# A change to a kernel

A Trainium2 kernel in Tile. Each change is traced through the code before it is run; then its result is given, and at the end why.

## The reference

~~~python
import numpy as np
import jax
import jax.numpy as jnp
def _softmax(x, axis=-1):
    return jax.nn.softmax(x, axis=axis)
def _gelu(x):
    return jax.nn.gelu(x, approximate=True)
def _silu(x):
    return jax.nn.silu(x)
def _sigmoid(x):
    return jax.nn.sigmoid(x)
def _layernorm(x, axis=-1, eps=1e-05):
    m = jnp.mean(x, axis=axis, keepdims=True)
    v = jnp.var(x, axis=axis, keepdims=True)
    return (x - m) / jnp.sqrt(v + eps)
def _scatter_add(tgt, idx, src, axis=0):
    return tgt.at[idx].add(src)
def _segment_sum(src, seg, n):
    return jax.ops.segment_sum(src, seg, n)
kernel_name = 'mk_recurrent_d1_jaxref_r8_0623eb'
def setup_inputs(seed: int=0):
    np.random.seed(seed)
    _w = jnp.asarray
    def _L0_attn_setup():
        import jax, jax.numpy as jnp
        import numpy as np
        B, S, H = (8, 128, 128)
        HEADS = 8
        HD = H // HEADS
        LAMBDA_INIT = 0.8
        LN_EPS = 1e-05
        key = jax.random.key(seed)
        ks = jax.random.split(key, 16)
        xavier = float(np.sqrt(6.0 / (H + H)))
        inp = {'hidden_states': jax.random.normal(ks[0], (B, S, H), dtype=jnp.float32), 'Wq': jax.random.uniform(ks[1], (H, H), jnp.float32, -xavier, xavier), 'bq': jnp.zeros((H,), jnp.float32), 'Wk': jax.random.uniform(ks[2], (H, H), jnp.float32, -xavier, xavier), 'bk': jnp.zeros((H,), jnp.float32), 'Wv': jax.random.uniform(ks[3], (H, H), jnp.float32, -xavier, xavier), 'bv': jnp.zeros((H,), jnp.float32), 'Wo': jax.random.uniform(ks[4], (H, H), jnp.float32, -xavier, xavier), 'bo': jnp.zeros((H,), jnp.float32), 'lambda_q1': 0.02 * jax.random.normal(ks[5], (HD,), jnp.float32), 'lambda_k1': 0.02 * jax.random.normal(ks[6], (HD,), jnp.float32), 'lambda_q2': 0.02 * jax.random.normal(ks[7], (HD,), jnp.float32), 'lambda_k2': 0.02 * jax.random.normal(ks[8], (HD,), jnp.float32), 'ln_w': jnp.ones((H,), jnp.float32), 'ln_b': jnp.zeros((H,), jnp.float32)}
        return inp
    _L0_attn_in = _L0_attn_setup()
    def _L0_ffn_setup():
        import jax, jax.numpy as jnp
        import numpy as np
        HIDDEN = 128
        NUM_EXPERTS = 8
        TOP_K = 2
        B, S = (2, 256)
        key = jax.random.key(seed)
        k1, k2, k3, k4, k5 = jax.random.split(key, 5)
        d, dff, E = (HIDDEN, 4 * HIDDEN, NUM_EXPERTS)
        x = jax.random.normal(k1, (B, S, d), dtype=jnp.float32)
        W1 = jax.random.normal(k2, (E, d, dff), dtype=jnp.float32) * (1.0 / np.sqrt(d))
        b1 = jax.random.normal(k3, (E, dff), dtype=jnp.float32) * 0.01
        W2 = jax.random.normal(k4, (E, dff, d), dtype=jnp.float32) * (1.0 / np.sqrt(dff))
        b2 = jax.random.normal(k5, (E, d), dtype=jnp.float32) * 0.01
        return {'x': x, 'W1': W1, 'b1': b1, 'W2': W2, 'b2': b2}
    _L0_ffn_in = _L0_ffn_setup()
    _d = {'L0_attn_hidden_states': _L0_attn_in['hidden_states'], 'L0_attn_Wq': _L0_attn_in['Wq'], 'L0_attn_bq': _L0_attn_in['bq'], 'L0_attn_Wk': _L0_attn_in['Wk'], 'L0_attn_bk': _L0_attn_in['bk'], 'L0_attn_Wv': _L0_attn_in['Wv'], 'L0_attn_bv': _L0_attn_in['bv'], 'L0_attn_Wo': _L0_attn_in['Wo'], 'L0_attn_bo': _L0_attn_in['bo'], 'L0_attn_lambda_q1': _L0_attn_in['lambda_q1'], 'L0_attn_lambda_k1': _L0_attn_in['lambda_k1'], 'L0_attn_lambda_q2': _L0_attn_in['lambda_q2'], 'L0_attn_lambda_k2': _L0_attn_in['lambda_k2'], 'L0_attn_ln_w': _L0_attn_in['ln_w'], 'L0_attn_ln_b': _L0_attn_in['ln_b'], 'L0_ffn_W1': _L0_ffn_in['W1'], 'L0_ffn_b1': _L0_ffn_in['b1'], 'L0_ffn_W2': _L0_ffn_in['W2'], 'L0_ffn_b2': _L0_ffn_in['b2']}
    _x0 = _d['L0_attn_hidden_states']
    _d['L0_attn_hidden_states'] = jax.random.normal(jax.random.fold_in(jax.random.key(seed), 1), (8, 512, 128), dtype=_x0.dtype)
    del _x0
    return _d
def reference(L0_attn_hidden_states, L0_attn_Wq, L0_attn_bq, L0_attn_Wk, L0_attn_bk, L0_attn_Wv, L0_attn_bv, L0_attn_Wo, L0_attn_bo, L0_attn_lambda_q1, L0_attn_lambda_k1, L0_attn_lambda_q2, L0_attn_lambda_k2, L0_attn_ln_w, L0_attn_ln_b, L0_ffn_W1, L0_ffn_b1, L0_ffn_W2, L0_ffn_b2):
    def _L0_attn_ref(hidden_states, Wq, bq, Wk, bk, Wv, bv, Wo, bo, lambda_q1, lambda_k1, lambda_q2, lambda_k2, ln_w, ln_b):
        import jax, jax.numpy as jnp
        import numpy as np
        B, S, H = (8, 128, 128)
        HEADS = 8
        HD = H // HEADS
        LAMBDA_INIT = 0.8
        LN_EPS = 1e-05
        b, s, h = hidden_states.shape
        q = hidden_states @ Wq + bq
        k = hidden_states @ Wk + bk
        v = hidden_states @ Wv + bv
        q = q.reshape(b, s, HEADS, HD).transpose(0, 2, 1, 3)
        k = k.reshape(b, s, HEADS, HD).transpose(0, 2, 1, 3)
        v = v.reshape(b, s, HEADS, HD).transpose(0, 2, 1, 3)
        scores = jnp.einsum('bhqd,bhkd->bhqk', q, k) / jnp.sqrt(jnp.float32(HD))
        attn = jax.nn.softmax(scores, axis=-1)
        half = HEADS // 2
        v1 = jnp.concatenate([v[:, :half], v[:, :half]], axis=1)
        v2 = jnp.concatenate([v[:, half:], v[:, half:]], axis=1)
        out1 = jnp.einsum('bhqk,bhkd->bhqd', attn, v1)
        out2 = jnp.einsum('bhqk,bhkd->bhqd', attn, v2)
        lam1 = jnp.exp(jnp.sum(lambda_q1 * lambda_k1))
        lam2 = jnp.exp(jnp.sum(lambda_q2 * lambda_k2))
        lam = lam1 - lam2 + LAMBDA_INIT
        attn_out = out1 - lam * out2
        attn_out = attn_out.transpose(0, 2, 1, 3).reshape(b, s, h)
        mu = jnp.mean(attn_out, axis=-1, keepdims=True)
        var = jnp.var(attn_out, axis=-1, keepdims=True)
        normed = (attn_out - mu) / jnp.sqrt(var + LN_EPS) * ln_w + ln_b
        attn_out = (1.0 - LAMBDA_INIT) * normed
        return attn_out @ Wo + bo
    def _L0_ffn_ref(x, W1, b1, W2, b2):
        import jax, jax.numpy as jnp
        import numpy as np
        HIDDEN = 128
        NUM_EXPERTS = 8
        TOP_K = 2
        B, S = (2, 256)
        Bm, Sm, d = x.shape
        E = W1.shape[0]
        x_flat = x.reshape(-1, d)
        h = jnp.mod(x_flat[:, :TOP_K].sum(axis=1).astype(jnp.int32), E)
        sel = jnp.stack([h, jnp.mod(h + 1, E)], axis=1)
        def step(acc, params):
            e, W1e, b1e, W2e, b2e = params
            w = jnp.any(sel == e, axis=1).astype(x.dtype) / TOP_K
            y = jnp.maximum(x_flat @ W1e + b1e, 0.0) @ W2e + b2e
            return (acc + w[:, None] * y, None)
        init = jnp.zeros_like(x_flat)
        out_flat, _ = jax.lax.scan(step, init, (jnp.arange(E), W1, b1, W2, b2))
        return out_flat.reshape(Bm, Sm, d)
    x = L0_attn_hidden_states
    xn = _layernorm(x, axis=-1)
    s = _L0_attn_ref(xn, L0_attn_Wq, L0_attn_bq, L0_attn_Wk, L0_attn_bk, L0_attn_Wv, L0_attn_bv, L0_attn_Wo, L0_attn_bo, L0_attn_lambda_q1, L0_attn_lambda_k1, L0_attn_lambda_q2, L0_attn_lambda_k2, L0_attn_ln_w, L0_attn_ln_b)
    g = _silu(_L0_ffn_ref(xn, L0_ffn_W1, L0_ffn_b1, L0_ffn_W2, L0_ffn_b2))
    x = x + s * g
    return x
_drawn_inputs = setup_inputs
def setup_inputs(seed=0):
    import zlib
    import numpy as np
    out = dict(_drawn_inputs(seed))
    spreads = {'L0_attn_bq': (0.0, 0.8),
     'L0_attn_bk': (0.0, 2.0),
     'L0_attn_bv': (0.0, 0.1),
     'L0_attn_bo': (0.0, 0.301),
     'L0_attn_ln_w': (1.0, 0.6),
     'L0_attn_ln_b': (0.0, 0.8)}
    factors = {'L0_attn_lambda_q1': 64.0,
     'L0_attn_lambda_k1': 45.911,
     'L0_attn_lambda_q2': 64.0,
     'L0_attn_lambda_k2': 64.0,
     'L0_ffn_b1': 42.798,
     'L0_ffn_b2': 31.351}
    for name, (base, spread) in spreads.items():
        noise = np.random.default_rng([zlib.crc32(name.encode()), seed]).standard_normal(out[name].shape)
        drawn = base * np.exp(spread * noise) if base else spread * noise
        out[name] = jnp.asarray(drawn.astype(out[name].dtype))
    for name, factor in factors.items():
        out[name] = (out[name] * factor).astype(out[name].dtype)
    return out
~~~

## The kernel

This version passes the check below. Parts that the changes do not touch are left out, as marked.

~~~python
# ... lines 1 to 5 stand in the diff
from concourse.masks import make_identity
from concourse._compat import with_exitstack
F32 = mybir.dt.float32
F16 = mybir.dt.float16
BF = mybir.dt.bfloat16
I32 = mybir.dt.int32
AF = mybir.ActivationFunctionType
ALU = mybir.AluOpType
AX = mybir.AxisListType
PSUM = bass.MemoryType.PSUM
P = 128
NB = 8
S = 512
D = 128
NH = 8
HD = 16
NJ = 4
NT = NB * NJ
E = 8
FF = 512
NFC = FF // P
EPS = 1e-5
LAMBDA_INIT = 0.8
NU = (NT * P + E * (P - 1)) // P
NUP = 40
# ... lines 31 to 40 stand in the diff
    tc: tile.TileContext,
    x, Wq, bq, Wk, bk, Wv, bv, Wo, bo, lq1, lk1, lq2, lk2, ln_w, ln_b,
# ... lines 43 to 50 stand in the diff
    scr_y = nc.dram_tensor("scr_y", [NU * P, D], F32, kind="Internal").ap()
    scr_e = nc.dram_tensor("scr_e", [E + 1, P, REC], F32, kind="Internal").ap()
    cst = ctx.enter_context(tc.tile_pool(name="cst", bufs=1))
    res = ctx.enter_context(tc.tile_pool(name="res", bufs=1))
    wk2 = ctx.enter_context(tc.tile_pool(name="wk2", bufs=2))
    wk3 = ctx.enter_context(tc.tile_pool(name="wk3", bufs=3))
    epool = ctx.enter_context(tc.tile_pool(name="epool", bufs=8))
    wpool = ctx.enter_context(tc.tile_pool(name="wpool", bufs=3))
    p_sc = ctx.enter_context(tc.tile_pool(name="p_sc", bufs=2, space=PSUM))
    p_mx = ctx.enter_context(tc.tile_pool(name="p_mx", bufs=2, space=PSUM))
    p_av = ctx.enter_context(tc.tile_pool(name="p_av", bufs=1, space=PSUM))
    p_h = ctx.enter_context(tc.tile_pool(name="p_h", bufs=1, space=PSUM))
    p_m = ctx.enter_context(tc.tile_pool(name="p_m", bufs=2, space=PSUM))
    def mtile(name, shape=None, dt=F32):
        return p_m.tile(shape or [P, 512], dt, tag="m", name=name)
    def const(name, shape, dt=F32):
# ... lines 67 to 101 stand in the diff
    nc.vector.tensor_copy(ident16, ident)
    iota_i = const("iota_i", [P, P], I32)
    nc.gpsimd.iota(iota_i, pattern=[[1, P]], base=0, channel_multiplier=0)
    iota_f = const("iota_f", [P, P])
    nc.vector.tensor_copy(iota_f, iota_i)
    iota_b = const("iota_b", [P, P], BF)
    nc.vector.tensor_copy(iota_b, iota_i)
    pid_i = const("pid_i", [P, 1], I32)
    nc.gpsimd.iota(pid_i, pattern=[[0, 1]], base=0, channel_multiplier=1)
    pid_f = const("pid_f", [P, 1])
    nc.vector.tensor_copy(pid_f, pid_i)
    upper = const("upper", [P, P], BF)
    nc.vector.tensor_scalar(upper, iota_f, pid_f, None, op0=ALU.is_gt)
    ones16 = const("ones16", [P, P], BF)
    nc.vector.memset(ones16, 1.0)
    mhalf = const("mhalf", [P, NT])
    nc.gpsimd.memset(mhalf, -0.5)
    wqp = const("wqp", [P, HD, NH])
    wkp = const("wkp", [P, HD, NH])
    nc.vector.tensor_scalar(
        wqp, wq_sb.rearrange("p (h d) -> p d h", d=HD), 0.25, None, op0=ALU.mult
    )
    nc.vector.tensor_copy(wkp, wk_sb.rearrange("p (h d) -> p d h", d=HD))
    wqp = wqp.rearrange("p d h -> p (d h)")
    wkp = wkp.rearrange("p d h -> p (d h)")
    identp = const("identp", [P, HD, NH])
    nc.vector.tensor_copy(identp, ident.rearrange("p (h d) -> p d h", d=HD))
    pb = mtile("ps_b")
    nc.tensor.matmul(
        pb[:, :2], lhsT=identp.rearrange("p d h -> p (d h)"), rhs=qkb, start=True, stop=True
    )
    qkbp = const("qkbp", [P, 2])
    nc.vector.tensor_scalar(qkbp[:, 0:1], pb[:, 0:1], 0.25, None, op0=ALU.mult)
    nc.vector.tensor_copy(qkbp[:, 1:2], pb[:, 1:2])
    lprod = const("lprod", [P, 2, HD])
    for i in range(2):
        nc.vector.tensor_mul(lprod[:, i, :], lam_in[:, 2 * i, :], lam_in[:, 2 * i + 1, :])
    lsum = const("lsum", [P, 2])
    nc.vector.tensor_reduce(lsum, lprod, AX.X, ALU.add)
    lexp = const("lexp", [P, 2])
    nc.scalar.activation(lexp, lsum, AF.Exp)
    nlam = const("nlam", [P, 1])
    nc.vector.tensor_sub(nlam, lexp[:, 1:2], lexp[:, 0:1])
    nc.vector.tensor_scalar(nlam, nlam, LAMBDA_INIT, None, op0=ALU.subtract)
    wvm = const("wvm", [P, D // 2])
    nc.vector.scalar_tensor_tensor(
        wvm, wv_sb[:, D // 2:], nlam, wv_sb[:, :D // 2], op0=ALU.mult, op1=ALU.add
    )
    bvm = const("bvm", [P, D // 2])
    nc.vector.scalar_tensor_tensor(
        bvm, bv_bc[:, D // 2:], nlam, bv_bc[:, :D // 2], op0=ALU.mult, op1=ALU.add
    )
    NST = 3
    qst = [const(f"qst{i}", [P, NH, S], BF) for i in range(NST)]
    kst = [const(f"kst{i}", [P, NH, S], BF) for i in range(NST)]
    vag = [const(f"vag{i}", [P, NJ, 4, 32]) for i in range(NB)]
# ... lines 158 to 172 stand in the diff
            nc.vector.bn_stats(st[:, j, :], src[:, j, :])
        for j in range(NJ):
# ... lines 175 to 194 stand in the diff
        nc.sync.dma_start(
            scr_x[b * NJ * P:(b + 1) * NJ * P].rearrange("(j p) d -> p j d", p=P),
# ... lines 197 to 203 stand in the diff
        xT = wk2.tile([P, S], F32, tag="xT", name=f"xT{b}")
        nc.scalar.copy(xT, tr)
        yield
        for w, bi, scr in ((wqp, 0, scr_q), (wkp, 1, scr_k)):
            ps = mtile(f"ps_qk{b}_{bi}")
# ... lines 209 to 233 stand in the diff
            nc.tensor.matmul(
                pv[:, j * 64:(j + 1) * 64], lhsT=xT[:, j * P:(j + 1) * P], rhs=wvm,
                start=True, stop=True,
            )
        nc.vector.tensor_tensor(
            vag[b][:, :, :, 0:HD],
            pv[:, :NJ * 64].rearrange("p (j h d) -> p j h d", j=NJ, d=HD),
            bvm.rearrange("p (h d) -> p h d", d=HD).unsqueeze(1).to_broadcast([P, NJ, 4, HD]),
            op=ALU.add,
# ... lines 243 to 254 stand in the diff
        mx = wk2.tile([P, 4 * NJ], F32, tag="mx", name=f"mx{gm}")
        for h in range(4 * g, 4 * g + 4):
            for j in range(NJ):
                ps = p_mx.tile([P, S], F32, tag="mx", name=f"ps_mx{b}_{h}_{j}")
                nc.tensor.matmul(
                    ps, lhsT=qs[0:96, h, j * P:(j + 1) * P], rhs=ks[0:96, h, :],
                    start=True, stop=True,
                )
                i = (h % 4) * NJ + j
                nc.vector.tensor_reduce(mx[:, i:i + 1], ps, AX.X, ALU.max)
                if h % 4 == 3 and j == NJ - 1:
                    break
                yield
        nm = wk2.tile([P, 2, 4 * NJ], BF, tag="nmx", name=f"nmx{gm}")
        nc.vector.tensor_scalar(nm[:, 0, :], mx, -1.0, None, op0=ALU.mult)
        nc.vector.scalar_tensor_tensor(
            nm[:, 1, :], mx, -1.0, nm[:, 0, :], op0=ALU.mult, op1=ALU.subtract
        )
        tp = mtile(f"ps_nm{gm}", [P, P], BF)
        nc.tensor.transpose(tp[0:32, :], nm.rearrange("p r c -> p (r c)"), ident16)
        nt = wk2.tile([32, P], BF, tag="nt", name=f"nt{gm}")
        nc.vector.tensor_copy(nt, tp[0:32, :])
        nc.sync.dma_start(scr_m[gm].rearrange("r c p -> (r c) p"), nt)
        nc.sync.dma_start(
            qs[96:98, 4 * g:4 * g + 4, :].rearrange("p h s -> p (h s)"),
            scr_m[gm].rearrange("r c p -> r (c p)"),
        )
        yield
    aS = {}
    def attention(gm):
        b, g = gm // 2, gm % 2
        qs, ks, va = qst[b % NST], kst[b % NST], vag[b]
        if True:
            av = p_av.tile([P, S], F32, tag="av", name=f"ps_av{b}_{g}")
            for c in range(NJ):
                es = []
                for jh in range(4):
                    h = 4 * g + jh
                    ps = p_sc.tile([P, S], F32, tag="sc", name=f"ps_sc{b}_{h}_{c}")
                    nc.tensor.matmul(
                        ps, lhsT=ks[0:98, h, c * P:(c + 1) * P], rhs=qs[0:98, h, :],
                        start=True, stop=True,
                    )
                    e = epool.tile([P, S], F32, tag="e", name=f"e{b}_{h}_{c}")
                    nc.scalar.activation(e, ps, AF.Exp)
                    es.append(e)
                    yield
# ... lines 302 to 306 left out
            avs = wk2.tile([P, S], F32, tag="avs", name=f"avs{b}_{g}")
            nc.scalar.copy(avs, av)
            fill.append(attn_out(b, g, avs))
    def attn_out(b, g, avs):
        tr = mtile(f"ps_a{b}_{g}")
        for j in range(NJ):
            nc.tensor.transpose(tr[:, j * P:(j + 1) * P], avs[:, j * P:(j + 1) * P], ident)
        tv = tr.rearrange("p (j h c) -> p j h c", j=NJ, c=32)
        rd = wk2.tile([P, NJ, 4], F32, tag="rd", name=f"rd{b}_{g}")
        nc.vector.reciprocal(rd, tv[:, :, :, HD])
        if g == 0:
            aS[b] = wk2.tile([P, NJ, D], F32, tag="aS", name=f"aS{b}")
        a = aS[b]
        nc.vector.tensor_tensor(
            a[:, :, g * 64:(g + 1) * 64].rearrange("p j (h d) -> p j h d", d=HD),
            tv[:, :, :, 0:HD], rd.unsqueeze(3).to_broadcast([P, NJ, 4, HD]), op=ALU.mult,
        )
        yield
# ... lines 325 to 331 stand in the diff
            nc.tensor.transpose(tr[:, j * P:(j + 1) * P], an[:, j, :], ident)
        aT = wk2.tile([P, S], F32, tag="aT", name=f"aT{b}")
        nc.scalar.copy(aT, tr)
        yield
        po = mtile(f"ps_o{b}")
        for j in range(NJ):
            nc.tensor.matmul(
                po[:, j * P:(j + 1) * P], lhsT=aT[:, j * P:(j + 1) * P], rhs=wop,
                start=True, stop=True,
            )
        s_sb = wk2.tile([P, NJ, D], F32, tag="an", name=f"s{b}")
        nc.vector.tensor_tensor(
            s_sb, po.rearrange("p (j d) -> p j d", d=D),
            bop.unsqueeze(1).to_broadcast([P, NJ, D]), op=ALU.add,
        )
        nc.sync.dma_start(scr_s[b], s_sb)
        yield
    osc = 0.5 * (1.0 - LAMBDA_INIT)
    wop = const("wop", [P, D])
    bop = const("bop", [P, D])
    def out_proj_setup():
        nc.vector.tensor_scalar(
            wop, wo_sb, lnwb[:, 0:1], osc, op0=ALU.mult, op1=ALU.mult
        )
        lb = const("lb", [P, P])
        nc.vector.tensor_scalar(
            lb, lnwb[:, 1:2].to_broadcast([P, P]), osc, None, op0=ALU.mult
        )
        ps = mtile("ps_bo")
        nc.tensor.matmul(ps[:, :D], lhsT=lb, rhs=wo_sb, start=True, stop=True)
# ... lines 362 to 413 stand in the diff
                nc.sync.dma_start(scr_e[E], rec)
# ... lines 415 to 421 stand in the diff
        tf = const("ff" + tag, [P, n])
        nc.vector.tensor_copy(tf, ti)
        gt = const("fg" + tag, [P, n])
        nc.vector.tensor_tensor(gt, tf, src, op=ALU.is_gt)
        nc.vector.tensor_sub(tf, tf, gt)
        return tf
    def routing():
        sg = const("sg", [P, NT])
        nc.vector.tensor_scalar(sg, s01, 0.0, None, op0=ALU.is_ge)
        nc.vector.tensor_scalar(sg, sg, 2.0, -1.0, op0=ALU.mult, op1=ALU.add)
        ab = const("ab", [P, NT])
        nc.vector.tensor_mul(ab, s01, sg)
        fl = floor_nonneg(ab, NT, "s")
        nc.vector.tensor_mul(fl, fl, sg)
        nc.vector.tensor_scalar(fl, fl, 32.0, None, op0=ALU.add)
        h8 = const("h8", [P, NT])
        nc.vector.tensor_scalar(h8, fl, 0.125, None, op0=ALU.mult)
        f8 = floor_nonneg(h8, NT, "h")
        hm = const("hm", [P, NT])
        nc.vector.scalar_tensor_tensor(hm, f8, -8.0, fl, op0=ALU.mult, op1=ALU.add)
        oh = const("oh", [P, E, NT])
        oh16 = const("oh16", [P, E, NT], BF)
        for g in range(E):
            nc.vector.tensor_scalar(oh[:, g, :], hm, float(g), None, op0=ALU.is_equal)
        nc.vector.tensor_copy(oh16, oh)
        yield
        rank = mtile("ps_rank")
        tot = mtile("ps_tot")
        ohf = oh16.rearrange("p g t -> p (g t)")
        nc.tensor.matmul(rank[:, :E * NT], lhsT=upper, rhs=ohf, start=True, stop=True)
        nc.tensor.matmul(tot[:, :E * NT], lhsT=ones16, rhs=ohf, start=True, stop=True)
        tots = const("tots", [P, E, NT])
        nc.vector.tensor_copy(tots.rearrange("p g t -> p (g t)"), tot[:, :E * NT])
        keep = const("keep", [P, E, NT])
        nc.vector.memset(keep, 1.0)
        nc.vector.memset(keep[:, :, 0:1], 0.0)
        cum = const("cum", [P, E, NT])
        nc.vector.tensor_tensor_scan(
            cum.rearrange("p g t -> p (g t)"), keep.rearrange("p g t -> p (g t)"),
            tots.rearrange("p g t -> p (g t)"), 0.0, op0=ALU.mult, op1=ALU.add,
        )
        tl = const("tl", [P, E])
        nc.vector.tensor_scalar(
            tl, cum[:, :, NT - 1], float(P - 1), 1.0 / P, op0=ALU.add, op1=ALU.mult
        )
        nt = floor_nonneg(tl, E, "t")
        end = const("end", [P, E])
        nc.vector.tensor_tensor_scan(
            end, keep[:, 0, 1:2].to_broadcast([P, E]), nt, 0.0, op0=ALU.mult, op1=ALU.add
        )
        beg = const("beg", [P, E])
        nc.vector.tensor_sub(beg, end, nt)
        nc.vector.tensor_scalar(beg, beg, float(P), None, op0=ALU.mult)
        at = const("at", [P, E, NT])
        nc.vector.tensor_sub(at, cum, tots)
        nc.vector.tensor_tensor(
            at, at, rank[:, :E * NT].rearrange("p (g t) -> p g t", t=NT), op=ALU.add
        )
        nc.vector.tensor_tensor(
            at, at, beg.unsqueeze(2).to_broadcast([P, E, NT]), op=ALU.add
        )
        nc.vector.tensor_mul(at, at, oh)
        pos = const("pos", [P, NT])
        nc.vector.tensor_reduce(pos, at.rearrange("p g t -> p t g"), AX.X, ALU.add)
        nc.vector.tensor_copy(pos_i, pos)
        pu = const("pu", [P, NT])
        nc.vector.tensor_scalar(pu, pos, 1.0 / P, None, op0=ALU.mult)
        pu = floor_nonneg(pu, NT, "u")
        pr = const("pr", [P, NT])
        nc.vector.scalar_tensor_tensor(
            pr, pu, -float(P), pos, op0=ALU.mult, op1=ALU.add
        )
        ge = const("ge", [P, NUP, E])
        nc.vector.tensor_tensor(
            ge, iota_f[:, :NUP].unsqueeze(2).to_broadcast([P, NUP, E]),
            end.unsqueeze(1).to_broadcast([P, NUP, E]), op=ALU.is_ge,
        )
# ... lines 499 to 505 stand in the diff
        nc.vector.tensor_tensor(
            beq, iota_b[:, :NUP].unsqueeze(1).to_broadcast([P, NT, NUP]),
            pu.unsqueeze(2).to_broadcast([P, NT, NUP]), op=ALU.is_equal,
        )
        bb = wk2.tile([P, NT, 2, NUP], BF, tag="pl2", name="bb", bufs=1)
        nc.vector.tensor_tensor(
            bb[:, :, 0, :], beq, iota_b[:, :NT].unsqueeze(2).to_broadcast([P, NT, NUP]),
            op=ALU.mult,
        )
        nc.vector.tensor_scalar(bb[:, :, 1, :], beq, pid_f, None, op0=ALU.mult)
        yield
        for t in range(NT):
            A = wk3.tile([P, P], BF, tag="A", name=f"A{t}")
            nc.vector.tensor_scalar(A, iota_b, pr[:, t:t + 1], None, op0=ALU.is_equal)
            nc.tensor.matmul(
                ps[:, :2 * NUP], lhsT=A, rhs=bb[:, t].rearrange("p r u -> p (r u)"),
                start=(t == 0), stop=(t == NT - 1),
            )
            if t % 8 == 7:
                yield
        iv = const("iv", [P, 2, NUP])
        nc.vector.tensor_copy(iv.rearrange("p r u -> p (r u)"), ps[:, :2 * NUP])
        ivf = const("ivf", [P, NUP])
        nc.vector.scalar_tensor_tensor(
            ivf, iv[:, 0, :], float(P), iv[:, 1, :], op0=ALU.mult, op1=ALU.add
        )
        nc.vector.tensor_copy(inv_i, ivf)
        yield
    slots = {}
    def slot_load(u):
        xg = wk3.tile([P, D], F32, tag="xg", name=f"xg{u}", bufs=4)
        nc.gpsimd.indirect_dma_start(
# ... lines 538 to 548 stand in the diff
            slot_load(0)
            slot_load(1)
        if u + 2 < NU:
            slot_load(u + 2)
        xg, w = slots.pop(u)
        tr = mtile(f"ps_x{u}")
        nc.tensor.transpose(tr[:, :P], xg, ident)
        xf = wk2.tile([P, P], F32, tag="xf", name=f"xf{u}")
        nc.scalar.activation(xf, tr[:, :P], AF.Copy, scale=XS)
        xh = wk2.tile([P, 2, P], F16, tag="xh", name=f"xh{u}")
        nc.gpsimd.tensor_scalar(xh[:, 0, :], xf, 1.0, 0.0, op0=ALU.mult, op1=ALU.add)
# ... lines 560 to 566 stand in the diff
                for n, (wi, xi) in enumerate(((0, 0), (0, 1), (1, 0))):
                    nc.tensor.matmul(
                        ph[:, c * P:(c + 1) * P],
                        lhsT=w1[:, e, wi * FF + c * P:wi * FF + (c + 1) * P],
                        rhs=xh[:, xi, :], start=(n == 0), stop=(n == 2),
                    )
                if c == 1:
# ... lines 574 to 595 stand in the diff
                    start=(e == 0 and c == 0), stop=(e == 1 and c == NFC - 1),
                )
                if c == 1:
                    yield
# ... lines 600 to 607 stand in the diff
        f = wk2.tile([P, NJ, D], F32, tag="f", name=f"f{b}")
        for j in range(NJ):
            t = b * NJ + j
            nc.gpsimd.indirect_dma_start(
# ... lines 612 to 618 stand in the diff
        th = wk2.tile([P, NJ, D], F32, tag="th", name=f"th{b}")
        nc.scalar.activation(th, f, AF.Tanh, scale=0.5)
        nc.vector.scalar_tensor_tensor(th, th, 1.0, f, op0=ALU.add, op1=ALU.mult)
        yield
        nc.gpsimd.tensor_tensor(th, th, sb, op=ALU.mult)
        nc.vector.tensor_tensor(xs, th, xs, op=ALU.add)
        nc.sync.dma_start(out[b].rearrange("(p j) d -> p j d", j=NJ), xs)
        yield
    fill = deque()
    back = deque()
    def take(q):
        while q:
            try:
                next(q[0])
                return True
            except StopIteration:
                q.popleft()
        return False
# ... lines 637 to 680 stand in the diff
        'L0_attn_ln_b', 'L0_ffn_W1', 'L0_ffn_b1', 'L0_ffn_W2', 'L0_ffn_b2']
_OUTS = [((8, 512, 128), 'float32')]
def kernel(**inputs):
    import numpy as _np
    import concourse.bacc as _bacc
    import concourse.tile as _tile
    from concourse import mybir as _mybir
    from concourse.bass_utils import run_bass_kernel_spmd as _run
    nc = _bacc.Bacc("TRN2", target_bir_lowering=False, num_devices=1)
    arrays, args = {}, []
    for name in _INS:
        a = _np.ascontiguousarray(inputs[name])
        if a.dtype.kind in "iu":
            a = a.astype(_np.int64)
        arrays[f"in_{name}_dram"] = a
        args.append(nc.dram_tensor(f"in_{name}_dram", a.shape, _mybir.dt.from_np(a.dtype), kind="ExternalInput").ap())
    for i, (shape, dtype) in enumerate(_OUTS):
        dt = _mybir.dt.from_np(_np.dtype(dtype))
        args.append(nc.dram_tensor(f"out_{i}_dram", shape, dt, kind="ExternalOutput").ap())
# ... lines 700 to 704 left out
~~~

## The check

Each version is built for the chip and then run in the instruction-level simulator with its race detector on. The run must end, and the outputs must be finite and agree with the reference within bounds. A version can fail by a data race, a semaphore race, a deadlock, NaN or inf, wrong values, a read of memory that it has not written, or a refusal by the build. The simulator fills memory that was never written with NaN and refuses most reads of bytes that still belong to an earlier tile. Tile gives a tile its slot at its first write; tiles of one tag take their slots in the order in which the code first writes them, while other ready work may be reordered; a deadlock over slots is found when the kernel is built. The race detector takes semaphore waits and drains, with what follows from them, as order. Queue order serves between TensorE's matmuls and transposes, except in the row-tile case below; on another engine it does not order a compute instruction's write after an earlier compute instruction's read, whatever the distance. It also counts as data races, when nothing orders them, two engines on one PSUM bank and 32-partition quadrant, reads included; two matmuls from different row tiles of one tiling mode into one bank and quadrant; and two Pool instructions in which different Q7 cores both read or both write the same 16 partitions, the cores being counted from each operand's start partition. A wait on an engine's compute instruction covers its earlier compute instructions. Most reads of SBUF or PSUM bytes last written under another tensor's name are refused, padding included.

## Change 1, to the kernel above

~~~diff
--- before.py
+++ after.py
@@ -1,5 +1,5 @@
 from collections import deque
-from contextlib import ExitStack
+from contextlib import ExitStack, nullcontext
 import concourse.bass as bass
 import concourse.tile as tile
 from concourse import bass_utils, mybir
@@ -31,10 +31,9 @@
 XS = 256.0
 WS = 256.0
 HS = XS * WS
-RW2 = FF
-RB1 = RW2 + FF
-RCC = RB1 + 2 * NFC
-REC = RCC + D
+RB1 = FF
+RB2 = RB1 + NFC
+REC = RB2 + D
 @with_exitstack
 def kernel_body(
     ctx: ExitStack,
@@ -43,8 +42,8 @@
     W1, b1, W2, b2, out,
 ):
     nc = tc.nc
-    scr_q = nc.dram_tensor("scr_q", [NB, 6, P, S], BF, kind="Internal").ap()
-    scr_k = nc.dram_tensor("scr_k", [NB, 6, P, S], BF, kind="Internal").ap()
+    scr_q = nc.dram_tensor("scr_q", [NB, 3, P, S], BF, kind="Internal").ap()
+    scr_k = nc.dram_tensor("scr_k", [NB, 3, P, S], BF, kind="Internal").ap()
     scr_m = nc.dram_tensor("scr_m", [2 * NB, 2, 4 * NJ, P], BF, kind="Internal").ap()
     scr_s = nc.dram_tensor("scr_s", [NB, P, NJ, D], F32, kind="Internal").ap()
     scr_x = nc.dram_tensor("scr_x", [NT * P, D], F32, kind="Internal").ap()
@@ -67,35 +66,37 @@
         return cst.tile(shape, dt, tag=name, name=name)
     xt = {}
     def load_x(b):
-        xt[b] = wk3.tile([P, NJ, D], F32, tag="xin", name=f"xin{b}", bufs=4)
+        if b % 2 == 0:
+            xt["t"] = wpool.tile([P, 2, NJ, D], F32, tag="w", name=f"xin{b}", bufs=4)
+        xt[b] = xt["t"][:, b % 2]
         nc.sync.dma_start(xt[b], x[b].rearrange("(p j) d -> p j d", j=NJ))
     load_x(0)
     wq_sb = const("wq_sb", [P, D])
     wk_sb = const("wk_sb", [P, D])
     wv_sb = const("wv_sb", [P, D])
     wo_sb = const("wo_sb", [P, D])
+    qkb = const("qkb", [P, 2])
+    bv_bc = const("bv_bc", [P, D])
+    lam_in = const("lam_in", [P, 4, HD])
+    lnwb = const("lnwb", [P, 2])
+    bo_bc = const("bo_bc", [P, D])
+    b1row = const("b1row", [E * NFC, P])
     nc.scalar.dma_start(wq_sb, Wq)
     nc.scalar.dma_start(wk_sb, Wk)
-    qkb = const("qkb", [P, 2])
-    nc.scalar.dma_start(qkb[:, 0:1], bq.rearrange("(p o) -> p o", o=1))
+    nc.sync.dma_start(qkb[:, 0:1], bq.rearrange("(p o) -> p o", o=1))
     nc.scalar.dma_start(qkb[:, 1:2], bk.rearrange("(p o) -> p o", o=1))
-    lam_in = const("lam_in", [P, 4, HD])
+    for b in range(1, NB):
+        load_x(b)
+    nc.scalar.dma_start(wv_sb, Wv)
     for i, l in enumerate((lq1, lk1, lq2, lk2)):
         nc.scalar.dma_start(lam_in[:, i, :], l.partition_broadcast(P))
-    nc.scalar.dma_start(wv_sb, Wv)
-    bv_bc = const("bv_bc", [P, D])
     nc.scalar.dma_start(bv_bc, bv.partition_broadcast(P))
-    load_x(1)
-    nc.sync.dma_start(wo_sb, Wo)
-    lnwb = const("lnwb", [P, 2])
-    nc.sync.dma_start(lnwb[:, 0:1], ln_w.rearrange("(p o) -> p o", o=1))
-    nc.sync.dma_start(lnwb[:, 1:2], ln_b.rearrange("(p o) -> p o", o=1))
-    bo_bc = const("bo_bc", [P, D])
-    nc.sync.dma_start(bo_bc, bo.partition_broadcast(P))
-    for b in range(2, 4):
-        load_x(b)
-    b1row = const("b1row", [E * NFC, P])
     nc.sync.dma_start(b1row, b1.rearrange("e (c p) -> (e c) p", p=P))
+    def late_loads():
+        nc.sync.dma_start(wo_sb, Wo)
+        nc.sync.dma_start(lnwb[:, 0:1], ln_w.rearrange("(p o) -> p o", o=1))
+        nc.sync.dma_start(lnwb[:, 1:2], ln_b.rearrange("(p o) -> p o", o=1))
+        nc.sync.dma_start(bo_bc, bo.partition_broadcast(P))
     ident = const("ident", [P, P])
     make_identity(nc, ident)
     ident16 = const("ident16", [P, P], BF)
@@ -158,15 +159,14 @@
     def fixed(b):
         nc.gpsimd.memset(vag[b][:, :, :, 17:32], 0.0)
         nc.gpsimd.memset(vag[b][:, :, :, 16:17], 1.0)
-    for t in kst:
-        nc.vector.memset(t[96:98], 1.0)
+    nc.gpsimd.memset(kst[0][96:98], 1.0)
     def rstd_of(mv, n, tag):
         ve = wk3.tile([P, n], F32, tag="ve" + tag, name="ve" + tag)
         nc.vector.tensor_scalar(ve, mv[:, :, 1], EPS, None, op0=ALU.add)
         r = wk3.tile([P, n], F32, tag="rs" + tag, name="rs" + tag)
         nc.gpsimd.tensor_tensor(r, ve, mhalf[:, :n], op=ALU.pow)
         return r
-    def norm_tiles(src, dst, tag, first):
+    def norm_tiles(src, dst, tag, eng=None, act=False):
         st = wk3.tile([P, NJ, 6], F32, tag="st" + tag, name="st" + tag)
         mv = wk3.tile([P, NJ, 2], F32, tag="mv" + tag, name="mv" + tag)
         for j in range(NJ):
@@ -175,20 +175,28 @@
             nc.vector.bn_aggr(mv[:, j, :], st[:, j, :])
         r = rstd_of(mv, NJ, tag)
         nm = wk3.tile([P, NJ], F32, tag="nm" + tag, name="nm" + tag)
-        nc.vector.tensor_scalar(nm, mv[:, :, 0], -1.0, None, op0=ALU.mult)
-        for j in range(NJ):
-            eng = nc.vector if first else nc.gpsimd
-            eng.tensor_scalar(
-                dst[:, j, :], src[:, j, :], nm[:, j:j + 1], r[:, j:j + 1],
-                op0=ALU.add, op1=ALU.mult,
-            )
+        if act:
+            nc.vector.scalar_tensor_tensor(
+                nm, mv[:, :, 0], -1.0, r, op0=ALU.mult, op1=ALU.mult
+            )
+        else:
+            nc.vector.tensor_scalar(nm, mv[:, :, 0], -1.0, None, op0=ALU.mult)
+        for j in range(NJ):
+            if act:
+                nc.scalar.activation(
+                    dst[:, j, :], src[:, j, :], AF.Identity,
+                    bias=nm[:, j:j + 1], scale=r[:, j:j + 1],
+                )
+            else:
+                eng.tensor_scalar(
+                    dst[:, j, :], src[:, j, :], nm[:, j:j + 1], r[:, j:j + 1],
+                    op0=ALU.add, op1=ALU.mult,
+                )
     s01 = const("s01", [P, NT])
     def layer_norm(b):
-        if b + 3 < NB and b > 0:
-            load_x(b + 3)
         xs = xt.pop(b)
         xn = epool.tile([P, NJ, D], F32, tag="e", name=f"xn{b}")
-        norm_tiles(xs, xn, "x", b == 0)
+        norm_tiles(xs, xn, "x", eng=nc.vector if b == 0 else None, act=b > 0)
         nc.vector.tensor_tensor(
             s01[:, b * NJ:(b + 1) * NJ], xn[:, :, 0], xn[:, :, 1], op=ALU.add
         )
@@ -197,7 +205,12 @@
             xn,
         )
         return xn
-    def prep(b, xn):
+    def prep(b, xn=None):
+        if xn is None:
+            xn = wk2.tile([P, NJ, D], F32, tag="xp", name=f"xp{b}")
+            nc.sync.dma_start(
+                xn, scr_x[b * NJ * P:(b + 1) * NJ * P].rearrange("(j p) d -> p j d", p=P)
+            )
         tr = mtile(f"ps_t{b}")
         for j in range(NJ):
             nc.tensor.transpose(tr[:, j * P:(j + 1) * P], xn[:, j, :], ident)
@@ -209,25 +222,21 @@
             nc.tensor.matmul(ps, lhsT=w, rhs=xT, start=True, stop=True)
             pl = wk2.tile([P, 3, S], BF, tag="pl", name=f"pl{b}_{bi}")
             r1 = wk2.tile([P, S], F32, tag="r1", name=f"r1{b}_{bi}")
-            nc.scalar.activation(pl[:, 0, :], ps, AF.Identity, bias=qkbp[:, bi:bi + 1])
+            h0 = 2 * bi
+            nc.scalar.activation(pl[:, h0, :], ps, AF.Identity, bias=qkbp[:, bi:bi + 1])
             nc.vector.scalar_tensor_tensor(
-                r1, ps, qkbp[:, bi:bi + 1], pl[:, 0, :], op0=ALU.add, op1=ALU.subtract
-            )
-            nc.gpsimd.tensor_scalar(
-                pl[:, 1, :], r1, 1.0, 0.0, op0=ALU.mult, op1=ALU.add
-            )
-            nc.gpsimd.tensor_tensor(pl[:, 2, :], r1, pl[:, 1, :], op=ALU.subtract)
-            yield
-            pick = (0, 0, 0, 1, 1, 2) if bi == 0 else (0, 1, 2, 0, 1, 0)
-            sv = scr[b].rearrange("t p s -> p t s")
-            if bi == 0:
-                nc.sync.dma_start(sv[:, 0:3, :], pl[:, 0:1, :].to_broadcast([P, 3, S]))
-                nc.sync.dma_start(sv[:, 3:5, :], pl[:, 1:2, :].to_broadcast([P, 2, S]))
-                nc.sync.dma_start(sv[:, 5:6, :], pl[:, 2:3, :])
+                r1, ps, qkbp[:, bi:bi + 1], pl[:, h0, :], op0=ALU.add, op1=ALU.subtract
+            )
+            pi = (0, 1, 2) if bi == 0 else (2, 1, 0)
+            if b == 0:
+                nc.vector.tensor_copy(pl[:, 1, :], r1)
+                nc.vector.tensor_tensor(pl[:, pi[2], :], r1, pl[:, 1, :], op=ALU.subtract)
             else:
-                nc.sync.dma_start(sv[:, 0:3, :], pl)
-                nc.sync.dma_start(sv[:, 3:5, :], pl[:, 0:2, :])
-                nc.sync.dma_start(sv[:, 5:6, :], pl[:, 0:1, :])
+                nc.gpsimd.tensor_scalar(
+                    pl[:, 1, :], r1, 1.0, 0.0, op0=ALU.mult, op1=ALU.add
+                )
+                nc.gpsimd.tensor_tensor(pl[:, pi[2], :], r1, pl[:, 1, :], op=ALU.subtract)
+            nc.sync.dma_start(scr[b].rearrange("t p s -> p t s"), pl)
             yield
         pv = mtile(f"ps_v{b}")
         for j in range(NJ):
@@ -243,12 +252,14 @@
         )
         fixed(b)
         yield
-    def load_stacks(b):
-        for dst, scr in ((qst, scr_q), (kst, scr_k)):
-            nc.sync.dma_start(
-                dst[b % NST][0:96].rearrange("p h s -> p (h s)"),
-                scr[b].rearrange("t (d h) s -> (t d) (h s)", h=NH),
-            )
+    def load_stacks(b, h0=0, h1=NH):
+        for dst, scr, lows in ((qst, scr_q, (0, 0, 0)), (kst, scr_k, (0, 1, 2))):
+            sv = scr[b].rearrange("t (d h) s -> (t d) h s", h=NH)
+            for row, n, lo in ((0, 48, lows[0]), (48, 32, lows[1]), (80, 16, lows[2])):
+                nc.sync.dma_start(
+                    dst[b % NST][row:row + n, h0:h1, :],
+                    sv[16 * lo:16 * lo + n, h0:h1, :],
+                )
     def rowmax(gm):
         b, g = gm // 2, gm % 2
         qs, ks = qst[b % NST], kst[b % NST]
@@ -325,7 +336,7 @@
         if g == 0:
             return
         an = wk2.tile([P, NJ, D], F32, tag="an", name=f"an{b}")
-        norm_tiles(a, an, "a", False)
+        norm_tiles(a, an, "a", eng=nc.gpsimd)
         yield
         tr = mtile(f"ps_at{b}")
         for j in range(NJ):
@@ -362,52 +373,32 @@
         nc.vector.scalar_tensor_tensor(
             bop, bo_bc, 0.5, ps[:, :D], op0=ALU.mult, op1=ALU.add
         )
-    nb1 = const("nb1", [P, E, NFC])
     def expert_setup():
+        b1s = const("b1s", [P, E, NFC])
         ps = mtile("ps_b1")
         nc.tensor.transpose(ps[:, :E * NFC], b1row, ident[:E * NFC, :E * NFC])
         nc.vector.tensor_scalar(
-            nb1.rearrange("p e c -> p (e c)"), ps[:, :E * NFC], -HS, None, op0=ALU.mult
-        )
-        yield
+            b1s.rearrange("p e c -> p (e c)"), ps[:, :E * NFC], HS, None, op0=ALU.mult
+        )
         for e in range(E):
             w1 = wk2.tile([P, FF], F32, tag="f", name=f"w1in{e}")
-            w2 = wk2.tile([P, NFC, D], F32, tag="th", name=f"w2in{e}")
             b2e = wk2.tile([P, 2, D], F32, tag="b2e", name=f"b2e{e}")
             nc.sync.dma_start(w1, W1[e])
-            nc.sync.dma_start(w2, W2[e].rearrange("(c p) d -> p c d", p=P))
             nc.sync.dma_start(b2e[:, 0, :], b2[e].partition_broadcast(P))
             nc.sync.dma_start(b2e[:, 1, :], b2[(e + 1) % E].partition_broadcast(P))
-            rec = wpool.tile([P, REC], F32, tag="w", name=f"rec{e}")
-            hl = rec[:, :RW2].bitcast(F16)
+            rec = wk2.tile([P, REC], F32, tag="rec", name=f"rec{e}")
+            hl = rec[:, :RB1].bitcast(F16)
             hi, lo = hl[:, 0:FF], hl[:, FF:2 * FF]
-            w2s = rec[:, RW2:RB1]
             nc.scalar.activation(hi, w1, AF.Copy, scale=WS)
             nc.vector.scalar_tensor_tensor(
                 lo, w1, WS, hi, op0=ALU.mult, op1=ALU.subtract
             )
+            nc.vector.tensor_copy(rec[:, RB1:RB2], b1s[:, e, :])
+            nc.gpsimd.tensor_tensor(
+                b2e[:, 0, :], b2e[:, 0, :], b2e[:, 1, :], op=ALU.add
+            )
             nc.gpsimd.tensor_scalar(
-                w2s, w2.rearrange("p c d -> p (c d)"), 0.5 / HS, 0.0,
-                op0=ALU.mult, op1=ALU.add,
-            )
-            nc.vector.tensor_copy(rec[:, RB1:RB1 + NFC], nb1[:, e, :])
-            nc.vector.tensor_scalar(
-                rec[:, RB1 + NFC:RCC], nb1[:, e, :], -1.0, None, op0=ALU.mult
-            )
-            nb = wk2.tile([P, NFC, P], F32, tag="aS", name=f"nb{e}")
-            nc.scalar.copy(nb, nb1[:, e, :].unsqueeze(2).to_broadcast([P, NFC, P]))
-            ps = mtile(f"ps_c{e}")
-            for c in range(NFC):
-                nc.tensor.matmul(
-                    ps[:, :D], lhsT=nb[:, c, :],
-                    rhs=w2s[:, c * D:(c + 1) * D],
-                    start=(c == 0), stop=(c == NFC - 1),
-                )
-            nc.vector.tensor_tensor(
-                b2e[:, 0, :], b2e[:, 0, :], b2e[:, 1, :], op=ALU.add
-            )
-            nc.vector.scalar_tensor_tensor(
-                rec[:, RCC:], b2e[:, 0, :], 0.5, ps[:, :D], op0=ALU.mult, op1=ALU.subtract
+                rec[:, RB2:], b2e[:, 0, :], 0.5, 0.0, op0=ALU.mult, op1=ALU.add
             )
             nc.sync.dma_start(scr_e[e], rec)
             if e == 0:
@@ -415,7 +406,7 @@
             yield
     inv_i = const("inv_i", [P, NUP], I32)
     pos_i = const("pos_i", [P, NT], I32)
-    grp_i = const("grp_i", [P, NUP], I32)
+    grp_i = const("grp_i", [P, 2, NUP], I32)
     def floor_nonneg(src, n, tag):
         ti = const("fi" + tag, [P, n], I32)
         nc.vector.tensor_copy(ti, src)
@@ -499,7 +490,13 @@
         gs = const("gs", [P, NUP])
         nc.vector.tensor_reduce(gs, ge, AX.X, ALU.add)
         nc.vector.tensor_scalar(gs, gs, float(E - 1), None, op0=ALU.min)
-        nc.vector.tensor_copy(grp_i, gs)
+        nc.vector.tensor_copy(grp_i[:, 0, :], gs)
+        g2 = const("g2", [P, NUP])
+        nc.vector.tensor_scalar(
+            g2, gs, float(E - 1), -float(E), op0=ALU.is_equal, op1=ALU.mult
+        )
+        nc.vector.scalar_tensor_tensor(g2, gs, 1.0, g2, op0=ALU.add, op1=ALU.add)
+        nc.vector.tensor_copy(grp_i[:, 1, :], g2)
         yield
         ps = mtile("ps_inv")
         beq = wk2.tile([P, NT, NUP], BF, tag="r1", name="beq")
@@ -538,11 +535,19 @@
             out=xg, out_offset=None, in_=scr_x,
             in_offset=bass.IndirectOffsetOnAxis(ap=inv_i[:, u:u + 1], axis=0),
         )
-        w = wpool.tile([P, 2, REC], F32, tag="w", name=f"w{u}")
-        r = nc.sync.value_load(grp_i[0:1, u:u + 1], min_val=0, max_val=E - 1)
-        nc.sync.dma_start(
-            w, scr_e[bass.ds(r, 2)].rearrange("e p f -> p e f")
-        )
+        w = wpool.tile([P, 2, REC + FF], F32, tag="w", name=f"w{u}", bufs=4)
+        with tc.issue_after(slots["dma"]) if "dma" in slots else nullcontext():
+            r = nc.sync.value_load(grp_i[0:1, 0, u:u + 1], min_val=0, max_val=E - 1)
+            r2 = nc.sync.value_load(grp_i[0:1, 1, u:u + 1], min_val=0, max_val=E - 1)
+            nc.sync.dma_start(
+                w[:, :, :REC], scr_e[bass.ds(r, 2)].rearrange("e p f -> p e f")
+            )
+            for e, ri in enumerate((r, r2)):
+                dma = nc.sync.dma_start(
+                    w[:, e, REC:].rearrange("p (o c d) -> p o c d", o=1, d=D),
+                    W2[bass.ds(ri, 1)].rearrange("e (c p) d -> p e c d", p=P),
+                )
+        slots["dma"] = dma.ins
         slots[u] = (xg, w)
     def slot(u):
         if u == 0:
@@ -560,7 +565,7 @@
         nc.gpsimd.tensor_tensor(xh[:, 1, :], xf, xh[:, 0, :], op=ALU.subtract)
         yield
         hid = []
-        w1 = w[:, :, :RW2].bitcast(F16)
+        w1 = w[:, :, :RB1].bitcast(F16)
         for e in range(2):
             ph = p_h.tile([P, FF], F32, tag="h", name=f"ps_h{u}_{e}")
             for c in range(NFC):
@@ -574,22 +579,22 @@
                     yield
             hd = wk2.tile([P, NFC, P], F32, tag="hd", name=f"hd{u}_{e}", bufs=3)
             if e == 0:
-                nbs = w[:, 0, RB1:RB1 + NFC]
-                nc.vector.tensor_tensor(
-                    hd, ph.rearrange("p (c t) -> p c t", t=P),
-                    nbs.unsqueeze(2).to_broadcast([P, NFC, P]), op=ALU.max,
-                )
+                for c in range(NFC):
+                    nc.vector.tensor_scalar(
+                        hd[:, c, :], ph[:, c * P:(c + 1) * P],
+                        w[:, 0, RB1 + c:RB1 + c + 1], 0.0, op0=ALU.add, op1=ALU.max,
+                    )
             else:
                 for c in range(NFC):
                     nc.scalar.activation(
                         hd[:, c, :], ph[:, c * P:(c + 1) * P], AF.Relu,
-                        bias=w[:, 1, RB1 + NFC + c:RB1 + NFC + c + 1],
+                        bias=w[:, 1, RB1 + c:RB1 + c + 1],
                     )
             hid.append(hd)
             yield
         py = mtile(f"ps_y{u}")
         for e in range(2):
-            w2s = w[:, e, RW2:RB1]
+            w2s = w[:, e, REC:]
             for c in range(NFC):
                 nc.tensor.matmul(
                     py[:, :D], lhsT=hid[e][:, c, :], rhs=w2s[:, c * D:(c + 1) * D],
@@ -600,8 +605,8 @@
             if e == 0:
                 yield
         ys = wk3.tile([P, D], F32, tag="ys", name=f"ys{u}")
-        nc.scalar.copy(ys, py[:, :D])
-        nc.gpsimd.tensor_tensor(ys, ys, w[:, 0, RCC:], op=ALU.add)
+        nc.scalar.activation(ys, py[:, :D], AF.Copy, scale=0.5 / HS)
+        nc.gpsimd.tensor_tensor(ys, ys, w[:, 0, RB2:REC], op=ALU.add)
         nc.sync.dma_start(scr_y[u * P:(u + 1) * P], ys)
         yield
     def finish(b):
@@ -612,7 +617,7 @@
                 out=f[:, j, :], out_offset=None, in_=scr_y,
                 in_offset=bass.IndirectOffsetOnAxis(ap=pos_i[:, t:t + 1], axis=0),
             )
-        xs = wk3.tile([P, NJ, D], F32, tag="xin", name=f"xo{b}", bufs=4)
+        xs = wk2.tile([P, NJ, D], F32, tag="xp", name=f"xo{b}")
         nc.sync.dma_start(xs, x[b].rearrange("(p j) d -> p j d", j=NJ))
         sb = wk2.tile([P, NJ, D], F32, tag="aS", name=f"sb{b}")
         nc.sync.dma_start(sb, scr_s[b])
@@ -637,44 +642,51 @@
     def drain(gen):
         for _ in gen:
             pass
-    drain(prep(0, layer_norm(0)))
-    load_stacks(0)
-    xns = {b: layer_norm(b) for b in range(1, NB)}
+    xns = {0: layer_norm(0)}
+    drain(prep(0, xns[0]))
+    load_stacks(0, 0, 4)
+    load_stacks(0, 4, 8)
+    for b in range(1, NB):
+        xns[b] = layer_norm(b)
     drain(rowmax(0))
-    for b in range(1, NB):
-        drain(prep(b, xns[b]))
-        if b < 2:
-            load_stacks(b)
+    drain(routing())
+    drain(expert_setup())
+    drain(prep(1, xns[1]))
+    load_stacks(1)
+    for i in (1, 2):
+        nc.gpsimd.memset(kst[i][96:98], 1.0)
+    drain(rowmax(1))
+    late_loads()
     out_proj_setup()
-    drain(routing())
-    drain(rowmax(1))
-    drain(expert_setup())
     for u in range(NU):
         back.append(slot(u))
     per = 16
+    last = 4
     total = 2 * NB * per
     n_back = NU * 9
     done = 0
     for gm in range(2 * NB):
         if gm % 2 == 0 and gm // 2 + 2 < NB:
+            drain(prep(gm // 2 + 2))
             load_stacks(gm // 2 + 2)
+        if gm == 2 * NB - last + 1:
+            while take(back):
+                pass
+            for b in range(NB - 1):
+                fill.append(finish(b))
         mxg = rowmax(gm + 2) if gm + 2 < 2 * NB else iter(())
         step = 0
         for _ in attention(gm):
             next(mxg, None)
             take(fill)
             step += 1
-            want = (gm * per + step) * n_back // (total - 32)
+            want = (gm * per + step) * n_back // (total - last * per)
             while done < want and take(back):
                 done += 1
         drain(mxg)
-    while take(back):
-        pass
     while take(fill):
         pass
-    fin = [finish(b) for b in range(NB)]
-    for f in fin:
-        drain(f)
+    drain(finish(NB - 1))
 _INS = ['L0_attn_hidden_states', 'L0_attn_Wq', 'L0_attn_bq', 'L0_attn_Wk', 'L0_attn_bk',
         'L0_attn_Wv', 'L0_attn_bv', 'L0_attn_Wo', 'L0_attn_bo', 'L0_attn_lambda_q1',
         'L0_attn_lambda_k1', 'L0_attn_lambda_q2', 'L0_attn_lambda_k2', 'L0_attn_ln_w',
~~~

### Trace

1. Hunks in order.
 - Imports gain `nullcontext`. The record shrinks: RB1 = 512, RB2 = 516, REC = 644. `scr_q` and `scr_k` go from 6 planes to 3.
 - `load_x` puts pairs of inputs in `wpool` tag `w`, bufs=4. Loads are reordered, and four move into `late_loads`.
 - The ones rows of `kst` are memset on GpSimd, for stack 0 first and for 1 and 2 later.
 - `norm_tiles` gains a ScalarE path. `prep` may reload `xn` through tag `xp`. The planes are stored once and expanded in `load_stacks`.
 - Expert records lose W2, and slots load W2 directly using `grp_i[:, 1]`. The bias, relu and output scaling are rewritten.
 - `finish` uses `xp`. The main loop is reordered, and `finish` for b = 0..6 is queued on `fill` at `gm == 2 * NB - last + 1`.

2. Do the six plane products survive? For q, `h0 = 0` and `pi[2] = 2`, so the planes are hi, mid, lo. For k, `h0 = 2` and `pi[2] = 0`, so they are lo, mid, hi. q rows 0–47 take planes 0,1,2; rows 48–79 take 0,1; rows 80–95 take 0. k uses offsets 0, 16 and 32: rows 0–47 are lo, mid, hi; rows 48–79 are mid, hi; rows 80–95 are hi. The pairs are hi·lo, mid·mid, lo·hi, hi·mid, mid·hi, hi·hi, the same six as before.

3. Are rows 96–97 written before attention reads `ks[0:98]`? `kst[0][96:98]` is memset early. The loop `for i in (1, 2)` does the others before any attention. `load_stacks` writes rows 0–95 only, so the ones remain for later batches. The q rows come from the DMA in `rowmax`.

4. Tag `w`: xin0, xin2, xin4 and xin6 take the four slots, each with 2·4·128·4 = 4096 B used of a 2·1156·4 = 9248 B slot. `w0` needs a slot that one of these four frees; xin0 is last read by `layer_norm(1)`. All eight layer norms are issued before any slot, so no cycle of slots appears. `xn` for eight batches fits `epool`'s eight buffers. Batches 2..7 are released after their `scr_x` store and s01 sum.

5. Space per partition, in bytes, from printed tiles: cst 86848 (stacks 49152 and `vag` 16384 among it), epool 16384, wpool 36992, wk2 about 61376, wk3 about 5696. The total is about 207296 against about 208 KiB. It fits by about 5.6 KiB. PSUM pools are unchanged at 2+2+1+1+2 = 8 banks.

6. Normalisation on ScalarE: bias = −mean·r and scale = r give (x − mean)·r. Bias and scale are `[P,1]` operands in SBUF, as the Trainium skill's ScalarE page permits for ACTIVATE.

7. Expert arithmetic. `b1s` holds HS·b1. Expert 0 does add then max with 0; expert 1 does Relu with that bias. Both give HS times the hidden value. The second matmul uses raw W2, and `scale=0.5 / HS` restores the half weight. `rec[:, RB2:]` holds half of b2[e] + b2[e+1], added once from `w[:, 0, RB2:REC]`. This agrees with the reference.

8. Second expert index: for gs = 3, g2 = 3 + 1 + 0 = 4. For gs = 7, the product is −8 and g2 = 0. `scr_e[E]` still receives record 0. The W2 view is `[128, 1, 4, 128]` on both sides, and chunk c holds rows c·128 + p, matching `hid[e][:, c, :]`. `REC + FF` = 1156 covers the destination exactly.

9. `issue_after(slots["dma"])` places each slot's register loads and DMAs behind the previous slot's last W2 DMA on the sync engine. Slots are taken in the same order u, so the extra edges follow the trace order. `slots.pop(u)` does not touch the key `"dma"`.

10. Late loads: `wo_sb`, `lnwb` and `bo_bc` are written in `late_loads()`, called just before `out_proj_setup()`, their first reader. `routing` reads `s01`, complete after the eight layer norms. `expert_setup` reads `b1row`, loaded at the start.

11. Reload in `prep(b)` for b = 2..7: the `scr_x` store was traced in `layer_norm(b)` before the read, so the DRAM dependency points the right way. Batch gm//2 + 2 is loaded at even gm, and `rowmax(gm + 2)` follows in the same trip. At gm = 0 that is batch 2, into stack 2.

12. Early finishes: does each `finish(b)` come after what it reads? It reads `scr_y` through gathers, and `scr_s[b]`. At gm = 16 − 4 + 1 = 13, `while take(back): pass` leaves none of the 39 slots, so `scr_y` is complete. Then `fill.append(finish(b))` runs for b = 0..6.

13. Who writes `scr_s[6]`? Only `nc.sync.dma_start(scr_s[b], s_sb)` at the end of `attn_out(6, 1)`; the g = 0 call leaves at `return`. `attn_out(6, 1)` is appended by `fill.append(attn_out(b, g, avs))` at the end of `attention(13)`, because 13 // 2 = 6 and 13 % 2 = 1. The queueing in step 12 happens before `attention(13)` is even started.

14. Could the queue still run it first? `take` does `next(q[0])` and moves on only after `q.popleft()`. At the start of gm 13 the queue is attn_out(6,0), finish(0), …, finish(6). attn_out(6,1) arrives after all of them. By count, gm 13 gives 16 takes from the printed yields: take 1 for attn_out(6,0), then two per finish, so finish(6) gets takes 14 and 15. Even with more or fewer yields, FIFO order puts all of finish(6) ahead of attn_out(6,1).

15. Neighbours: attn_out(5,1) was appended after gm 11 and needs four takes, done in gm 12, so `finish(5)` is sound. Batch 7 is drained last, after `fill` empties, so `finish(NB - 1)` is sound. Only batch 6 is wrong.

16. What finish(6) sees: Tile derives dependencies from trace order, so the DMA `sb <- scr_s[6]` has no earlier writer to wait for. The later write waits for this read as a WAR. This is therefore ordered, not a race, and closes no cycle. `scr_s[6]` is internal DRAM never written at that point and so is NaN-filled. `nc.gpsimd.tensor_tensor(th, th, sb, op=ALU.mult)` then makes NaN, and `xs` carries it to `out[6]`.

17. Weighing: steps 2–11 close, with SBUF space the tightest of them. The fault of steps 13–16 is certain on every schedule, since it is fixed in trace order. The forecast is that batch 6 multiplies by unwritten memory and NaN turns up. The same event could instead be reported as a read of unwritten memory, but the NaN fill makes the NaN report more likely.

Verdict before the run: it produces NaN or inf (chance of passing: 3 in 100).

### Result

The version produced NaN or inf.

~~~text
NonfiniteError: scr_s has 65536 nan elements, 100%
~~~

## Trying a fix

Steps 13 and 14 found this fault. The 65536 elements are 128 · 4 · 128, exactly one batch of `scr_s`, and 100% NaN fits `scr_s[6]` before its only store. A repair must queue `finish(6)` behind `attn_out(6, 1)`; queueing it at gm 14 keeps it early.

~~~diff
--- before.py
+++ after.py
@@ -673,6 +673,8 @@
             while take(back):
                 pass
-            for b in range(NB - 1):
+            for b in range(NB - 2):
                 fill.append(finish(b))
+        if gm == 2 * NB - last + 2:
+            fill.append(finish(NB - 2))
         mxg = rowmax(gm + 2) if gm + 2 < 2 * NB else iter(())
         step = 0
~~~

At the start of gm 14, `attn_out(6, 1)` is already in `fill`, so FIFO order stores `scr_s[6]` before `finish(6)` reads it. Batches 0 to 5 are stored before gm 13. Tiles and space are unchanged, and `sb6` now follows the last read of `aS6`. The main risk is a hidden Pool race: `kst[...][96:98]` is written by core 0, while full-height memsets use core 6 there. Passing remains likelier. Chance of passing: 80 in 100.

The patched version passed the check.

The run confirms the order that the patch gives and passes with no Pool race reported, so the risk named in the forecast did not show; the patched version was not run on a chip. The patch cures the fault: `finish(6)` is queued one trip later, behind its writer. It gives up only that one early place, and the early queueing of the other batches stays. No other printed place needs mending, since batch 7 is drained after `fill` empties.

## Why change 1 failed

The rule: a read traced before its writer gets no dependency on it, because Tile derives dependencies from the accesses traced so far. In the original kernel, `fin` was built and drained after `while take(fill)` had emptied the queue, so every writer came first.

A chip (not run) would be harmed: batch 6 would be multiplied by whatever that DRAM held.

The trace in hindsight. The forecast was right and by the true cause. Steps 13 and 14 decide it, and both hold. The six plane pairs also recount correctly. The sum in step 5 is false: the printed wk2 tiles, padded to 32 B, come to 65472 B and not 61376 B, a gap as large as one two-buffer tag of 2048 B. The total is therefore 211392 B, and it fits by about 1,400 B, not by about 5.6 KiB. The conclusion that the space suffices still stands. The result settles the doubt in step 17: the NaN was reported, at `scr_s` itself and so ahead of the multiply quoted in step 16. The patched version, which leaves the rest unchanged, supports the conclusions of steps 2 to 11 in the simulator only. The 16 takes in step 14 rest partly on left-out lines of `attention`, but the FIFO argument does not need them.

To carry over. When consumers are moved earlier onto a shared FIFO of generators, check for every index queued, and first of all for the last, that its producer has already been traced or appended ahead of it, particularly where the producer is appended only at the end of the current loop trip.
